# A change to a kernel

A Trainium2 kernel in raw Bass. Each change is traced through the code before it is run; then its result is given, and at the end why.

## The inputs

The reference program's inputs, by name, type and shape:

~~~text
L0_attn_x: float32 [4, 1024, 128]
L0_attn_ln_gamma: float32 [128]
L0_attn_ln_beta: float32 [128]
L0_attn_w_qkv: float32 [128, 384]
L0_attn_b_qkv: float32 [384]
L0_attn_w_out: float32 [128, 128]
L0_attn_b_out: float32 [128]
L0_ffn_W_fc: float32 [512, 128]
L0_ffn_W_proj: float32 [128, 512]
L1_attn_Wq: float32 [128, 128]
L1_attn_bq: float32 [128]
L1_attn_Wk: float32 [128, 128]
L1_attn_bk: float32 [128]
L1_attn_Wv: float32 [128, 128]
L1_attn_bv: float32 [128]
L1_attn_Wo: float32 [128, 128]
L1_attn_bo: float32 [128]
L1_ffn_cn_w1: float32 [128, 128]
L1_ffn_cn_b1: float32 [128]
L1_ffn_cn_w2: float32 [128, 64]
L1_ffn_cn_b2: float32 [64]
L1_ffn_cn_w3: float32 [64, 32]
L1_ffn_cn_b3: float32 [32]
L1_ffn_cn_w4: float32 [32, 1]
L1_ffn_cn_b4: float32 [1]
L1_ffn_gc_w1: float32 [128, 64]
L1_ffn_gc_b1: float32 [64]
L1_ffn_gc_w2: float32 [64, 32]
L1_ffn_gc_b2: float32 [32]
L1_ffn_gc_w3: float32 [32, 1]
L1_ffn_gc_b3: float32 [1]
L1_ffn_adaptive_range: float32 [1]
~~~

## The kernel

This version passes the check below. Parts that the changes do not touch are left out, as marked.

~~~python
from contextlib import ExitStack
import numpy as np
import concourse.bass as bass
from concourse import mybir
F32 = mybir.dt.float32
F32R = mybir.dt.float32r
BF16 = mybir.dt.bfloat16
I32 = mybir.dt.int32
ALU = mybir.AluOpType
ACT = mybir.ActivationFunctionType
AX = mybir.AxisListType
P = 128
B, T, C = 4, 1024, 128
# ... lines 14 to 16 left out
BT = T // P
HALF = 512
HT = HALF // P
G = 4
# ... lines 21 to 38 left out
H1, H2 = C // 2, C // 4
# ... lines 40 to 44 left out
COUPLING_LOADS = 23
# ... lines 46 to 69 left out
def by_columns(nc, out, weight, rows, start=True, stop=True):
    for c in range(0, P, COLUMN):
        ins = nc.tensor.matmul(out[c:c + COLUMN, :], weight[:, c:c + COLUMN], rows, start=start, stop=stop, tile_position=(0, c))
    return ins
class Chain:
    def __init__(self, eng, sem, base=0):
        self.eng, self.sem, self.base, self.n = eng, sem, base, 0
    def mark(self, ins):
        self.n += 1
        ins.then_inc(self.sem, 1)
    def wait(self):
        self.eng.wait_ge(self.sem, self.base + self.n)
    def after(self, ins):
        self.mark(ins)
        self.wait()
# ... lines 85 to 91 left out
RING = 4
# ... lines 93 to 108 left out
            "ident": sb("ident", [P, P]), "ident_bf": sb("ident_bf", [P, P], BF16),
            "mask_kq": sb("mask_kq", [P, P], BF16), "mask_qk": sb("mask_qk", [P, P], BF16),
            "x": sb("x", [P, NT, C]),
            "xn": sb("xn", [P, NT, C]),
# ... lines 113 to 116 left out
            "parts": [sb(f"parts{hf}", [P, 2, 2, HALF], F32R) for hf in range(2)],
# ... lines 118 to 173 left out
    for mask, sign in ((s["mask_kq"], 1), (s["mask_qk"], -1)):
# ... lines 175 to 177 left out
    for hf in range(2):
        tok = slice(T * (B - 1) + HALF * hf, T * (B - 1) + HALF * hf + HALF)
        for z, rows in enumerate((s["q_hl"][0], s["k_hl"][0])):
            sp.dma_start(rows[:, :, tok], s["parts"][hf][:, z, :, :].bitcast(F32)).then_inc(sems[hf], 16)
# ... lines 182 to 209 left out
        ins = pool.tensor_copy(s["vt"][b % 2][:, :, :, :, at:at + D].rearrange("p t g j d -> p (t g) j d"), by_head)
    return ins
def prologue(nc, a, s, x_t):
    M = 2 * B
    with ExitStack() as ctx:
        def sb(name, shape, dt=F32):
            return ctx.enter_context(nc.sbuf_tensor(f"p_{name}", shape, dt))
        def ps(name):
            return ctx.enter_context(nc.psum_tensor(f"p_{name}", [P, HALF], F32))
        sem = Semaphores(nc, s["ctx"], "p_")
# ... lines 220 to 231 left out
        parts, ext = s["early"] + s["parts"], s["ext"]
# ... lines 233 to 243 left out
        stored = [s[f"stored0{n}"] for n in range(4)]
        def h_t(m):
            return s["y"][:, HT * m:HT * m + HT, :].rearrange("p t c -> p (t c)")
        with nc.Block() as block:
            @block.sync
            def _(sp):
                for hf in range(2):
                    tiles = slice(HT * hf, HT * hf + HT)
# ... lines 252 to 316 left out
            def _(act):
# ... lines 318 to 337 left out
                for m in range(M):
# ... lines 339 to 341 left out
                    for z in range(2):
# ... lines 343 to 350 left out
                        nc.scalar.activation(square[hf][:, z, :], pq[hf][z][:, :], ACT.Square,
                                             bias=b_col[:, z:z + 1]).then_inc(squared, 1)
# ... lines 353 to 361 left out
            def _(dve):
# ... lines 363 to 444 left out
                for m in range(2, M):
# ... lines 446 to 450 left out
                    if m in (5, 6):
# ... lines 452 to 456 left out
                        for s2 in range(2):
                            dst, src, add = v_columns(misc, s["vt"][0], s["bv0"], hf, s2)
# ... lines 459 to 471 left out
            def _(pe):
# ... lines 473 to 480 left out
                        ins = nc.tensor.transpose(tr[m % 2][:, t * P:(t + 1) * P], hs[:, HT * m + t, :], s["ident"][:, :])
                    ins.then_inc(tr_ps, 1)
                def norms_of(m):
                    hf = m % 2
                    pe.wait_ge(squared, 2 * m + 2)
                    if m >= 2 and hf == 0:
                        pe.wait_ge(norm_in, m // 2)
                    for z in range(2):
                        at = 2 * KN * hf + KN * z
                        ins = nc.tensor.matmul(pn[at:at + KN, :], s["head_of"][:, :], square[hf][:, z, :],
                                               start=True, stop=True, tile_position=(0, at))
                    ins.then_inc(norm_ps, 1)
# ... lines 493 to 517 left out
                            ins = nc.tensor.transpose(misc[:, n * P:(n + 1) * P], fc[:, n, :], s["ident"][:, :])
# ... lines 519 to 521 left out
                            ins = nc.tensor.transpose(misc[:, n * P:(n + 1) * P], proj[:, n * P:(n + 1) * P], s["ident"][:, :])
# ... lines 523 to 531 left out
                nc.tensor.matmul(tr[0][0:1, 0:P], top[:, :], s["ident"][:, :], start=True, stop=True).then_inc(peak_turned, 1)
def first_row_maxima(nc, a, s):
    with ExitStack() as ctx:
        def sb(name, shape, dt=F32):
            return ctx.enter_context(nc.sbuf_tensor(f"m0_{name}", shape, dt))
        room = {
            "q_now": sb("q_now", [P, P], F32R)[:, :], "k_now": sb("k_now", [P, T], F32R)[:, :],
            "maxima": sb("maxima", [P, NT, H])[:, :, :], "base": sb("base", [P, BT, H])[:, :, :],
            "parts": sb("parts", [P, NT, P // H, H], BF16)[:, :, :, :], "rows": sb("rows", [3 * H, N])[:, :],
            "sc": [ctx.enter_context(nc.psum_tensor(f"m0_sc{n}", [P, T], F32))[:, :] for n in range(G)],
# ... lines 542 to 553 left out
def row_maxima(nc, a, s, layer, room):
    causal = layer == 1
    sem = Semaphores(nc, s["ctx"], f"m{layer}_")
    START = 1
    q_st, k_st = s["q_st"], s["k_st"]
    q_now, k_now, maxima, base, parts, rows, sc = (room[x] for x in ("q_now", "k_now", "maxima", "base", "parts", "rows", "sc"))
# ... lines 560 to 615 left out
    def dve_part(dve):
        if causal:
            dve.wait_ge(room["flagged"], room["flag_count"])
        with dve.If(dve.value_load(s["flag"][0:1, 0:1], min_val=0, max_val=1) > 0):
# ... lines 620 to 630 left out
            with dve.Fori(0, B) as b:
                for gp in range(2):
                    with dve.Fori(0, 2) as gs:
                        with dve.Fori(0, BT) as qt:
# ... lines 635 to 641 left out
                            for i in range(G):
                                source = sc[i]
                                if causal:
                                    source, done = masked, now * (2 * G - 1) + 2 * i + 1
# ... lines 646 to 660 left out
            for b in range(B):
                tiles = slice(b * BT, (b + 1) * BT)
# ... lines 663 to 678 left out
    work.update(stats=sb("stats", [P, HT, 6]), moments=sb("moments", [P, HT, 2]))
# ... lines 680 to 690 left out
        ins = nc.vector.tensor_scalar_add(work["var"][:, :], moments[:, :, 1], EPS)
    else:
        ins = root_step(nc, k - HT - 2, *(work[x][:, :] for x in ("var", "fix", "root", "rstd")))
# ... lines 694 to 696 left out
        ins = nc.vector.tensor_scalar(s["xs1"][:, HT * hf + n, :], s["x"][:, first + n, :], work["moments"][:, n, 0:1],
                                      work["rstd"][:, n:n + 1], ALU.subtract, ALU.mult)
    return ins
def side_fills():
    fills = []
    for b in range(B + 1):
        def fill(kind, batch, hf, *steps):
            fills.append((kind, batch, hf, [PER // 2 * b + at for at in steps]))
# ... lines 705 to 739 left out
def first_attention(nc, a, s, ctx, room):
    S = B * PER
# ... lines 742 to 758 left out
    sem = Semaphores(nc, s["ctx"], "a0_")
    q_st, k_st, vt, parts = s["q_st"], s["k_st"], s["vt"], s["parts"]
    probs = room["ring"]
    own, late = (t[:, :, :, :].bitcast(F32).rearrange("p z n t -> p (z n) t") for t in s["early"])
    hidden = [own[:, f, :] for f in range(FC)]
    on, xs1, norms = s["on"], s["xs1"], s["norms1"]
    turn = [late[:, n, :] for n in range(2)]
    recip = sb("recip", [P, HALF // 32, 2])
    mix = [late[:, 2 + hf, :].rearrange("p (t c) -> p t c", c=C) for hf in range(2)]
# ... lines 768 to 774 left out
    side_tiles = side[:, :].rearrange("p (t c) -> p t c", c=C)
# ... lines 776 to 778 left out
    side_ps, side_in, hid_rdy = sem("side_ps"), sem("side_in"), sem("hid_rdy")
    xs0_rdy, skip_rdy, spiked, th_rdy, gated = (sem(x) for x in ("xs0_rdy", "skip_rdy", "spiked", "th_rdy", "gated"))
    scaled, updated, ln1, xs1_rdy, scaled_w = (sem(x) for x in ("scaled", "updated", "ln1", "xs1_rdy", "scaled_w"))
    sq_rdy = sem("sq_rdy")
    stored = [s[f"stored1{hf}"] for hf in range(2)]
    def tiles(b, hf):
        return slice(BT * b + HT * hf, BT * b + HT * hf + HT)
# ... lines 786 to 804 left out
        for name, slots, wait in (("L0_attn_w_out", s["wo_x"], s["wo_in"]), ("L1_attn_Wo", s["wo_x1"], s["w1_in"])):
# ... lines 806 to 827 left out
    def act_part(act):
        for t in range(S):
            b, gp, qh, gs, kt = place(t)
            if t >= RING:
                act.wait_ge(pv_done, t - RING + 1)
            for pair in range(2):
                unit = 2 * t + pair
                act.wait_ge(scored, unit + 1)
                nc.scalar.activation(probs[t % RING][:, 2 * pair:2 * pair + 2, :], scores[unit % SLOTS][:, :, :],
                                     ACT.Exp).then_inc(expd, 1)
# ... lines 838 to 842 left out
    def pool_part(pool):
        def update(b, hf):
            pool.wait_ge(side_in, fill_index("mix", b, hf) + 1)
            pool.wait_ge(gated, 2 * b + hf + 1)
            pool.tensor_tensor(mix[hf][:, :, :], mix[hf][:, :, :], s["y"][:, tiles(b, hf), :], ALU.mult).then_inc(scaled, 1)
            pool.wait_ge(scaled, 2 * b + hf + 1)
            x = s["x"][:, tiles(b, hf), :]
            pool.tensor_tensor(x, x, mix[hf][:, :, :], ALU.add).then_inc(updated, 1)
        def skips(b):
            for hf in range(2):
                pool.wait_ge(xs0_rdy, 2 * b + hf + 1)
                skip = s["xn"][:, tiles(b, hf), :]
                pool.tensor_tensor(skip, skip, s["bo"][:, 0:1, :].broadcast_to([P, HT, C]), ALU.add).then_inc(skip_rdy, 1)
        def squares(b, hf):
            for f in range(FC):
                pool.wait_ge(side_in, fill_index("fc", b, (hf, f)) + 1)
                pool.tensor_tensor(hidden[f], hidden[f], hidden[f], ALU.mult).then_inc(hid_rdy, 1)
        def norm_squares(b, hf):
            for z in range(2):
                pool.wait_ge(side_in, fill_index("qk"[z], b, hf) + 1)
                if b > 0:
                    pool.wait_ge(side_in, fill_index("norm", b - 1, hf) + 1)
                high = parts[hf][:, z, 0, :].bitcast(F32)
                pool.tensor_tensor(square[hf][:, z, :], high, high, ALU.mult).then_inc(sq_rdy, 1)
# ... lines 867 to 880 left out
    def dve_part(dve):
# ... lines 882 to 913 left out
        def gate(b, hf):
            y = s["y"][:, tiles(b, hf), :]
            dve.wait_ge(th_rdy, 2 * b + hf + 1)
            nc.vector.scalar_tensor_tensor(y, th[hf][:, :, :], 1.0, y, ALU.add, ALU.mult).then_inc(gated, 1)
        def extra(b, r):
            if b == 0 and r == 9:
                dve.wait_ge(s["wo_in"], 16 * (G + 2))
                nc.vector.tensor_scalar_mul(s["wo_x"][:, :], s["wo_x"][:, :], GATE_SCALE)
                nc.vector.tensor_scalar_mul(s["bo"][:, 0, :], s["bo"][:, 0, :], GATE_SCALE).then_inc(scaled_w, 1)
            if b == 0 and r == 13:
                dve.wait_ge(s["w1_in"], 16 * (G + 6))
                nc.vector.tensor_scalar_mul(s["wo_x1"][:, :], s["wo_x1"][:, :], 0.5)
# ... lines 926 to 933 stand in the diff
                        ins = nc.vector.tensor_scalar(s["xn"][:, n, :], s["x"][:, n, :], s["mean"][:, n:n + 1],
                                                      s["skip_r"][:, n:n + 1], ALU.subtract, ALU.mult)
                    if r % 2 == 0:
# ... lines 937 to 943 left out
            for hf, at, own in ((1, 6, b - 1), (0, 29, b)):
                if 0 <= own < B and not (own == B - 1 and hf == 1):
# ... lines 946 to 951 left out
                    if r == at + 2:
                        norm1.wait()
                        normed_half(nc, s, work, first, hf).then_inc(xs1_rdy, 1)
        def evacuate(n, kind, b, hf):
            dve.wait_ge(side_ps, n + 1)
# ... lines 957 to 964 left out
            elif kind == "v0":
                if b >= 2:
                    dve.wait_ge(pv_done, PER * (b - 1))
                for s2 in range(2):
                    dst, src, add = v_columns(side, vt[b % 2], s["bv0"], hf, s2)
# ... lines 970 to 974 left out
                ins = nc.vector.tensor_tensor(mix[hf][:, :, :], side_tiles, s["xn"][:, tiles(b, hf), :], ALU.add)
# ... lines 976 to 981 left out
            elif kind in ("q", "k"):
                z = "qk".index(kind)
                bias = s["b_col1"][:, z:z + 1]
                high, low = parts[hf][:, z, 0, :], parts[hf][:, z, 1, :]
                if b == 0:
                    dve.wait_ge(s[f"stored0{2 + hf}"], 64)
                else:
                    dve.wait_ge(stored[hf], 32 * b)
# ... lines 990 to 993 left out
                ins = nc.vector.tensor_tensor(s["xn"][:, tiles(b, hf), :], side_tiles, s["bv1"][:, :, :], ALU.add)
# ... lines 995 to 1005 left out
    def pe_part(pe):
# ... lines 1007 to 1035 left out
        def piece_of(n, kind, b, hf, piece, pieces):
# ... lines 1037 to 1052 left out
            elif kind == "xt":
                pe.wait_ge(xs1_rdy, 2 * b + hf + 1)
                for t in range(HT):
                    ins = nc.tensor.transpose(side_tiles[:, t, :], xs1[:, HT * hf + t, :], s["ident"][:, :])
# ... lines 1057 to 1067 left out
            if piece == pieces - 1:
                ins.then_inc(side_ps, 1)
# ... lines 1070 to 1082 left out
def load_coupling_weights(sp, a, s):
# ... lines 1084 to 1092 left out
    for hf in range(2):
        wide, narrow = slice(H1 * hf, H1 * hf + H1), slice(H2 * hf, H2 * hf + H2)
        loads += [(cn["w3"][wide, narrow], a["L1_ffn_cn_w3"]), (cn["b2"][wide, :], column("L1_ffn_cn_b2"))]
    for q in range(P // H2):
        rows = slice(H2 * q, H2 * q + H2)
        loads += [(cn["w4"][rows, :], a["L1_ffn_cn_w4"]), (cn["b3"][rows, :], column("L1_ffn_cn_b3"))]
    assert len(loads) == COUPLING_LOADS
    for dst, src in loads:
        sp.dma_start(dst, src).then_inc(s["cn_in"], 16)
STREAMS = 2
# ... lines 1103 to 1111 stand in the diff
        return ctx.enter_context(nc.sbuf_tensor(f"n_{name}", shape, dt))
    sem = Semaphores(nc, s["ctx"], "n_")
    ROUNDS = STREAMS * CYCLES
    OWN = B - 1
    Q = P // 4
    w1, w2, w3, w4, b1, b2, b3, g1, g2, g3, gb1, gb2, scalars = (s["cn"][name] for name in (
        "w1", "w2", "w3", "w4", "b1", "b2", "b3", "g1", "g2", "g3", "gb1", "gb2", "scalars"))
    parts, on, xs1, norms = s["parts"], s["on"], s["xs1"], s["norms1"]
    w4_all, g3_all = sb("w4_all", [P, P]), sb("g3_all", [H2, P])
    half_b, sign, ranged = sb("half_b", [P, 2]), sb("sign", [P, 1]), sb("ranged", [P, 1])
    slope, lift, floor = sb("slope", [P, 1]), sb("lift", [P, 1]), sb("floor", [P, 1])
    above, inverse = sb("above", [P, 2]), sb("inverse", [P, 1])
    warm = sb("warm", [P, 2])
    mean = sb("mean", [P, B])
    u1, u2 = sb("gu1", [H1, B]), sb("gu2", [H2, B])
    gf, offset = sb("gf", [P, B]), sb("offset", [P, B])
    ring = room["ring"]
    h1 = [ring[0][:, 2 * k:2 * k + 2, :] for k in range(2)]
    h2, h3 = ring[1][:, 0:2, :], ring[1][:, 2, :]
# ... lines 1131 to 1137 stand in the diff
    top, peak = sb("top", [2 * KN, 1]), sb("peak", [1, 2 * KN])
    ps = pa, pb = room["ps"]
    layered, squashed = (sem.many(x, STREAMS) for x in ("layered", "squashed"))
    twisted = room["twisted"]
# ... lines 1142 to 1148 stand in the diff
    xt = s["y"][:, :, :].rearrange("p t c -> p (t c)")
    def state(b):
        return xt[:, T * b:T * b + T]
    def half(b, hf):
        return xt[:, T * b + HALF * hf:T * b + HALF * hf + HALF]
    def tiles(hf):
        return slice(BT * OWN + HT * hf, BT * OWN + HT * hf + HT)
    def by_tile(bank):
        return bank.rearrange("p (t c) -> p t c", c=C)
# ... lines 1158 to 1163 left out
    def ps_count(name):
        return SIDE_PS.index(name) + 1
    def act_count(name):
        return SIDE_ACT.index(name) + 1
    def dve_count(name):
        return SIDE_DVE.index(name) + 1
    attended = room["attended"]
    room["drained"] = (squashed[(ROUNDS - 1) % 2], squash_count(ROUNDS - 1, "t1"))
    def sp_part(sp):
# ... lines 1173 to 1177 left out
            sp.dma_start(s["q_st"][own, :, :].bitcast(F32), s["one_ext"].rearrange("(g j) t -> j g t", g=NG)).then_inc(ext_in, 16)
        for hf in range(2):
            sp.wait_ge(stored[hf], 32 * (B - 1))
        for gp in range(2):
# ... lines 1182 to 1191 stand in the diff
        sp.wait_ge(ext_in, 16 * 6)
    def pool_part(pool):
        def squares(hf):
            for z in range(2):
                pool.wait_ge(side_act, act_count(f"{'qk'[z]}3{hf}"))
                high = parts[hf][:, z, 0, :].bitcast(F32)
                pool.tensor_tensor(square[hf][:, z, :], high, high, ALU.mult).then_inc(sq_rdy, 1)
# ... lines 1199 to 1206 stand in the diff
    def act_part(act):
        def gelu(n, name, out, source, bias):
            z = n % 2
            nc.scalar.activation(out, source, ACT.Gelu, bias=bias[:, 0:1]).then_inc(squashed[z], 1)
        def first_layer(n, k):
            act.wait_ge(layered[n % 2], layer_count(n, f"w1b{k}"))
            gelu(n, f"g1b{k}", h1[k][:, :, :], ps[n % 2][:, 2 * k:2 * k + 2, :], b1)
        def second_layer(n):
            act.wait_ge(layered[n % 2], layer_count(n, "w2b1"))
            gelu(n, "g2", h2[:, :, :], ps[n % 2][:, 0:2, :], b2)
# ... lines 1217 to 1219 left out
        def couple(n, k):
            z = n % 2
            t = th[z][k][:, :, :]
            if k == 0:
                act.wait_ge(layered[z], layer_count(n, "w4"))
                if n < 2:
                    act.wait_ge(const, 2)
            nc.scalar.activation(t, ps[z][:, 2 * k:2 * k + 2, :], ACT.Tanh, bias=half_b[:, 0:1],
# ... lines 1228 to 1248 stand in the diff
            if k < 2:
                u, gb = ((u1, gb1), (u2, gb2))[k]
                nc.scalar.activation(u[:, cols], bank[0:u.shape[0], 0:2], ACT.Gelu, bias=gb[:, 0:1]).then_inc(gact, 1)
                return
            act.wait_ge(const, 2)
            nc.scalar.activation(gf[:, cols], bank[:, 0:2], ACT.Tanh, bias=half_b[:, 1:2], scale=0.5).then_inc(gact, 1)
            act.wait_ge(gact, 3 * z + 3)
            nc.scalar.activation(offset[:, cols], gf[:, cols], ACT.Identity, bias=floor[:, 0:1],
                                 scale=lift[:, 0:1]).then_inc(offs, 1)
        act.wait_ge(s["cn_in"], 16 * COUPLING_LOADS)
# ... lines 1259 to 1279 stand in the diff
            if n == 1:
# ... lines 1281 to 1304 stand in the diff
        def sums(hf):
            dve.wait_ge(side_act, act_count(f"xt3{hf}"))
            ch.mark(nc.vector.reduce_sum(s["xn_sums"][:, 2 * OWN + hf:2 * OWN + hf + 1], half(OWN, hf), axis=AX.X))
        def means(z):
            cols = slice(2 * z, 2 * z + 2)
            ch.after(nc.vector.reduce_sum(mean[:, cols], s["xn_sums"][:, 4 * z:4 * z + 4].rearrange("p (b t) -> p b t", b=2),
                                          axis=AX.X))
            nc.vector.tensor_scalar_mul(mean[:, cols], mean[:, cols], 1.0 / T).then_inc(mean_rdy, 1)
        def twist(n, k):
            z = n % 2
            out, t = state(2 * z + k), th[z][k][:, :, :].rearrange("p h t -> p (h t)")
            moved = change[k].rearrange("p h t -> p (h t)")
            if n < 2 and k == 0:
# ... lines 1318 to 1324 stand in the diff
                                                     out[src, :], ALU.add, ALU.mult)
            links.after(ins)
# ... lines 1327 to 1349 stand in the diff
        ins = nc.vector.tensor_tensor(mix[:, :, :], by_tile(pb[:, 1, :]), s["xn"][:, tiles(1), :], ALU.add)
        ins.then_inc(side_dve, 1)
        dve.wait_ge(side_dve, dve_count("mix31"))
        norm.after(nc.vector.tensor_tensor(mix[:, :, :], mix[:, :, :], s["y"][:, tiles(1), :], ALU.mult))
        norm.after(nc.vector.tensor_tensor(s["x"][:, tiles(1), :], s["x"][:, tiles(1), :], mix[:, :, :], ALU.add))
        for k in range(HALF_NORM_OPS):
# ... lines 1356 to 1366 stand in the diff
        twist(0, 0)
        flagged = Chain(dve, peaks)
# ... lines 1369 to 1375 stand in the diff
                dve.wait_ge(side_dve, dve_count("n31"))
                flagged.mark(nc.vector.reduce_max(top[:, :], norms[:, :], axis=AX.X))
        dve.wait_ge(peak_turned, 1)
        flagged.after(nc.vector.tensor_copy(peak[:, :], pb[0:1, 3, 0:2 * KN]))
        flagged.after(nc.vector.tensor_tensor(peak[:, 0:H], peak[:, 0:H], peak[:, KN:KN + H], ALU.mult))
        flagged.after(nc.vector.reduce_max(peak[:, H:H + 1], peak[:, 0:H], axis=AX.X))
# ... lines 1382 to 1385 left out
        dve.wait_ge(*room["drained"])
        nc.vector.memset(room["o_ps"], 0.0).then_inc(room["o_clear"], 1)
        twist(ROUNDS - 1, 1)
    def pe_part(pe):
        def first_layer(n, k):
            z = n % 2
            if n >= 2:
                pe.wait_ge(twisted[z], batch_count(n - 2, k))
            for hf in range(2):
                ins = nc.tensor.matmul(ps[z][:, 2 * k + hf, :], w1[:, :], half(2 * z + k, hf), start=True, stop=True)
            ins.then_inc(layered[z], 1)
        def second_layer(n, k):
            z = n % 2
            pe.wait_ge(squashed[z], squash_count(n, f"g1b{k}"))
            for hf in range(2):
                ins = nc.tensor.matmul(ps[z][H1 * hf:H1 * hf + H1, k, :], w2[:, :], h1[k][:, hf, :],
                                       start=True, stop=True, tile_position=(0, H1 * hf))
            ins.then_inc(layered[z], 1)
# ... lines 1404 to 1410 left out
        def last_layer(n):
            z = n % 2
            pe.wait_ge(squashed[z], squash_count(n, "g3"))
            if n == 0:
                pe.wait_ge(const, 2)
            if n == 1:
                pe.wait_ge(gact, 6)
# ... lines 1418 to 1422 left out
        def global_layer(z, k, bank):
            cols = slice(2 * z, 2 * z + 2)
            if k == 0:
                pe.wait_ge(mean_rdy, z + 1)
            else:
                pe.wait_ge(gact, 3 * z + k)
            if k == 2:
# ... lines 1430 to 1448 stand in the diff
                ins = nc.tensor.matmul(bank[KN * z:KN * z + KN, :], s["head_of"][:, :], square[hf][:, z, :],
                                       start=True, stop=True, tile_position=(0, KN * z))
            ins.then_inc(side_ps, 1)
        pe.wait_ge(s["cn_in"], 16 * COUPLING_LOADS)
        pe.wait_ge(*attended["side_in"])
        pe.wait_ge(*attended["slots"][1])
# ... lines 1455 to 1489 stand in the diff
                    pe.wait_ge(side_dve, dve_count("n31"))
                last_layer(n - 1)
# ... lines 1492 to 1504 stand in the diff
                pe.wait_ge(peaks, 1)
                nc.tensor.matmul(pb[0:1, 3, 0:2 * KN], top[:, :], s["ident"][0:2 * KN, 0:2 * KN], start=True,
                                 stop=True).then_inc(peak_turned, 1)
            third_layer(n)
            if n == 1:
                global_layer(1, 1, pb[:, 3, :])
                global_layer(1, 2, pb[:, 3, :])
        pe.wait_ge(peaks, 2)
# ... lines 1513 to 1519 left out
def causal_steps():
    steps = []
    for gp in range(2):
        for qh in range(2):
# ... lines 1524 to 1531 left out
            for n, (pieces, masked) in enumerate(blocks):
                steps.append((gp, qh, pieces, masked, n == 0, n == len(blocks) - 1))
    return steps
def second_fills(per):
    fills = []
    for b in range(B + 1):
# ... lines 1538 to 1543 stand in the diff
        if b < B:
            fill("z", b, 0, 6)
            fill("z", b, 1, 7)
            fill("mix", b, 0, 15)
    return fills
def second_attention(nc, a, s, out_t, ctx, room):
    plan = causal_steps()
    PER1 = len(plan)
    S = B * PER1
# ... lines 1553 to 1568 left out
    sem = Semaphores(nc, s["ctx"], "a1_")
    q_st, k_st, vt, on = s["q_st"], s["k_st"], s["vt"], s["on"]
    probs = room["ring"]
    turn = [s["ext"][0][:, HALF * n:HALF * n + HALF] for n in range(2)]
# ... lines 1573 to 1579 stand in the diff
    staged = s["staged"][1]
    scored, expd, pv_done, masked = sem("scored"), sem("expd"), sem("pv_done"), sem("masked")
    o_clear, o_free, end_link, on_rdy = room["o_clear"], sem("o_free"), sem("end_link"), sem("on_rdy")
    side_ps, side_in, th_rdy, gated = sem("side_ps"), sem("side_in"), sem("th_rdy"), sem("gated")
# ... lines 1584 to 1586 left out
    kept = sem.many("kept", 2)
    def tiles(b, hf):
        return slice(BT * b + HT * hf, BT * b + HT * hf + HT)
# ... lines 1590 to 1592 left out
    def sp_part(sp):
# ... lines 1594 to 1597 left out
        def keep(b, hf):
            sp.wait_ge(updated, 2 * b + hf + 1)
            sp.dma_start(out_t[:, tiles(b, hf), :], s["x"][:, tiles(b, hf), :]).then_inc(kept[hf], 16)
        for hf in range(2):
# ... lines 1602 to 1610 left out
        for k in range(2):
            sp.wait_ge(tailed[k], 1)
            sp.dma_start(out_t[:, tail_tiles(k), :], s["x"][:, tail_tiles(k), :]).then_inc(kept[k], 16)
        sp.wait_ge(kept[0], 16 * (B + 1))
        sp.wait_ge(kept[1], 16 * B)
    def act_part(act):
        for t in range(S):
            b, r = divmod(t, PER1)
            if t == 2:
                act.wait_ge(twisted[0], 2 * CYCLES)
            if t >= RING:
                act.wait_ge(pv_done, t - RING + 1)
            for pair in range(2):
                unit = 2 * t + pair
                act.wait_ge(scored, unit + 1)
                nc.scalar.activation(probs[t % RING][:, 2 * pair:2 * pair + 2, :],
                                     scores[unit % SLOTS][:, :, :], ACT.Exp).then_inc(expd, 1)
            for hf in range(2):
                if r == TANH_AT[hf]:
# ... lines 1630 to 1632 left out
                    nc.scalar.activation(th[hf][:, :, :], s["y"][:, tiles(b, hf), :], ACT.Tanh, scale=0.5).then_inc(th_rdy, 1)
    def pool_part(pool):
        def update(b, hf):
            pool.wait_ge(side_in, fill_index("mix", b, hf) + 1)
            pool.wait_ge(gated, 2 * b + hf + 1)
            pool.tensor_tensor(mix[hf][:, :, :], mix[hf][:, :, :], s["y"][:, tiles(b, hf), :], ALU.mult).then_inc(scaled, 1)
            pool.wait_ge(scaled, 2 * b + hf + 1)
            x = s["x"][:, tiles(b, hf), :]
            pool.tensor_tensor(x, x, mix[hf][:, :, :], ALU.add).then_inc(updated, 1)
# ... lines 1642 to 1651 left out
        for t in range(S):
# ... lines 1653 to 1661 left out
            if b == B - 1 and r == 24:
                pool.wait_ge(gated, 2 * B)
                pool.tensor_tensor(mix[1][:, :, :], s["y"][:, tiles(b, 1), :], s["bo"][:, 1:2, :].broadcast_to([P, HT, C]),
                                   ALU.mult).then_inc(lifted, 1)
                pool.wait_ge(lifted, 1)
                x = s["x"][:, tiles(b, 1), :]
                pool.tensor_tensor(x, x, mix[1][:, :, :], ALU.add).then_inc(lifted, 1)
# ... lines 1669 to 1672 left out
        pool.tensor_tensor(x, x, mix[1][:, 0:2, :], ALU.add).then_inc(tailed[0], 1)
    def dve_part(dve):
        ends = Chain(dve, end_link)
        def lift(e):
# ... lines 1677 to 1691 left out
        def evacuate(n, kind, b, hf):
            dve.wait_ge(side_ps, n + 1)
            if kind == "v":
                nc.vector.tensor_tensor(s["xn"][:, tiles(b, hf), :], side_tiles, s["bv1"][:, :, :], ALU.add).then_inc(side_in, 1)
            elif kind == "z":
                nc.vector.tensor_copy(s["y"][:, tiles(b, hf), :], side_tiles).then_inc(side_in, 1)
            elif kind == "mix":
                if b > 0:
                    dve.wait_ge(updated, 2 * (b - 1) + hf + 1)
                nc.vector.tensor_tensor(mix[hf][:, :, :], side_tiles, s["bo"][:, 1:2, :].broadcast_to([P, HT, C]),
                                        ALU.add).then_inc(side_in, 1)
# ... lines 1703 to 1711 left out
        def gain(k):
# ... lines 1713 to 1716 left out
            nc.vector.tensor_tensor(mix[1][:, 2 * k:2 * k + 2, :], banks, s["y"][:, tail_tiles(k), :], ALU.mult).then_inc(gained, 1)
# ... lines 1718 to 1739 left out
        nc.vector.tensor_tensor(x, x, mix[1][:, 2:4, :], ALU.add).then_inc(tailed[1], 1)
    def pe_part(pe):
        def score(t):
# ... lines 1743 to 1748 left out
            for unit in (2 * t, 2 * t + 1):
                if unit >= SLOTS:
                    pe.wait_ge(expd, unit - SLOTS + 1)
                elif unit == SLOTS - 1:
                    pe.wait_ge(*room["freed"][0])
# ... lines 1754 to 1802 left out
        def piece_of(n, kind, b, hf, piece, pieces):
            if piece == 0:
                pe.wait_ge(side_in, n)
            if kind == "z":
                pe.wait_ge(twisted[b // 2], 2 * (CYCLES - 1) + b % 2 + 1)
                for t in range(HT):
                    ins = nc.tensor.transpose(side_tiles[:, t, :], s["y"][:, BT * b + HT * hf + t, :], s["ident"][:, :])
# ... lines 1810 to 1816 stand in the diff
                    ins = by_columns(nc, side_tiles[:, t, :], on[hf][:, t * P:(t + 1) * P], s["wo_x1"][:, :])
            if piece == pieces - 1:
                ins.then_inc(side_ps, 1)
        for pair in range(LAST):
# ... lines 1821 to 1837 left out
def attentions(nc, a, s, out_t):
    with ExitStack() as ctx:
        def sb(name, shape, dt=F32):
            return ctx.enter_context(nc.sbuf_tensor(f"c_{name}", shape, dt))
        sem = Semaphores(nc, s["ctx"], "c_")
        ring = sb("ring", [P, RING * G, HALF])
        flat = ring[:, :, :].rearrange("p n t -> p (n t)")
# ... lines 1845 to 1851 stand in the diff
        }
        at = N + NT * P // 2
        room.update({
            "rows": flat[0:3 * H, 0:N], "allowed": flat[:, at:at + 2 * T - P],
            "parts": flat[:, N:at].bitcast(BF16).rearrange("p (n r h) -> p n r h", r=P // H, h=H),
            "q_now": sb("q_now", [P, P], F32R)[:, :], "k_now": s["parts"][0][:, 0, :, :].rearrange("p n t -> p (n t)"), "masked": s["ext"][1][:, :],
# ... lines 1858 to 1917 left out
    for name, value in [(n, inputs[n]) for n in _INS] + list(position_rows().items()):
# ... lines 1919 to 1925 left out
~~~

## The check

Each version is built for the chip and then run in the instruction-level simulator with its race detector on. The run must end, and the outputs must be finite and agree with the reference within bounds. A version can fail by a data race, a semaphore race, a deadlock, NaN or inf, wrong values, a read of memory that it has not written, or a refusal by the build. The simulator fills memory that was never written with NaN and refuses most reads of bytes that still belong to an earlier tile.

## Change 1, to the kernel above

~~~diff
--- before.py
+++ after.py
@@ -926,8 +926,10 @@
                 nc.vector.tensor_scalar_mul(s["bo"][:, 1, :], s["bo"][:, 1, :], 0.5)
                 nc.vector.tensor_scalar_mul(s["w1"][:, 0, :], s["w1"][:, 0, :], SCALE)
                 nc.vector.tensor_scalar_mul(s["b_col1"][:, 0:1], s["b_col1"][:, 0:1], SCALE).then_inc(scaled_w, 1)
-            if b > 0 and r == 1:
+            if b > 0 and r == (0 if b == B else 1):
                 gate(b - 1, 1)
+            if b == 1 and r == 3:
+                room["constants"](dve)
             if b < B:
                 if 1 <= r <= HT:
                     for n in (BT * b + 2 * r - 2, BT * b + 2 * r - 1):
@@ -1103,9 +1105,9 @@
 TINY = 1.0e-12
 LAYERS = ("w1b0", "w1b1", "w2b0", "w2b1", "w3", "w4")
 SQUASHES = ("g1b0", "g1b1", "g2", "g3", "t0", "t1")
-SIDE_PS = ("xt30", "mix31", "q30", "k30", "xt31", "v30", "n30", "q31", "k31", "n31")
-SIDE_ACT = ("xt30", "q30", "k30", "xt31", "raw_q31", "q31", "raw_k31", "k31")
-SIDE_DVE = ("mix31", "q30", "k30", "v30", "n30", "n31")
+SIDE_PS = ("xt30", "mix31", "q30", "k30", "xt31", "n30", "q31", "k31", "n31")
+SIDE_ACT = ("xt30", "raw_q30", "q30", "raw_k30", "k30", "xt31", "raw_q31", "q31", "raw_k31", "k31")
+SIDE_DVE = ("mix31", "n30", "n31")
 FLAG_OPS = 5
 def middle(nc, a, s, ctx, room):
     def sb(name, shape, dt=F32):
@@ -1131,7 +1133,7 @@
     th = [[ring[2][:, 2 * k:2 * k + 2, :] for k in range(2)], room["th1"]]
     change = [s["early"][0][:, k, :, :].bitcast(F32) for k in range(2)]
     late = s["early"][1][:, :, :, :].bitcast(F32).rearrange("p z n t -> p (z n) t")
-    mix, xt31 = late[:, 0, :].rearrange("p (t c) -> p t c", c=C), room["xt31"]
+    mix, kept = late[:, 0, :].rearrange("p (t c) -> p t c", c=C), room["kept"]
     raw = [late[:, 2 + z, :] for z in range(2)]
     square = [s["ext"][0][:, HALF * hf:HALF * hf + HALF].bitcast(BF16).rearrange("p (z t) -> p z t", z=2) for hf in range(2)]
     work = half_norm_tiles(sb)
@@ -1142,7 +1144,7 @@
     side_ps, side_act, side_dve = sem("side_ps"), sem("side_act"), sem("side_dve")
     const, mean_rdy, gps, gact, offs = (sem(x) for x in ("const", "mean_rdy", "gps", "gact", "offs"))
     chain, twist_link, norm1 = sem("chain"), sem("twist_link"), sem("norm1")
-    peaks, low_rdy = room["flagged"], sem("low_rdy")
+    peaks, low_rdy, const_link = room["flagged"], sem("low_rdy"), sem("const_link")
     xs1_rdy, saved, sq_rdy, peak_turned = (sem(x) for x in ("xs1_rdy", "saved", "sq_rdy", "peak_turned"))
     ext_in = sem("ext_in")
     stored = [s[f"stored1{hf}"] for hf in range(2)]
@@ -1182,10 +1184,7 @@
             load_pair(sp, s, 1, 0, gp, s["staged"][1][gp])
         for hf in range(2):
             for z in range(2):
-                if hf == 0:
-                    sp.wait_ge(side_dve, dve_count(f"{'qk'[z]}30"))
-                else:
-                    sp.wait_ge(low_rdy, z + 1)
+                sp.wait_ge(low_rdy, 2 * hf + z + 1)
                 rows = (s["q_hl"][1], s["k_hl"][1])[z]
                 tok = slice(T * OWN + HALF * hf, T * OWN + HALF * hf + HALF)
                 sp.dma_start(rows[:, :, tok], parts[hf][:, z, :, :].bitcast(F32)).then_inc(stored[hf], 16)
@@ -1199,8 +1198,10 @@
         pool.wait_ge(*attended["pv_done"])
         pool.wait_ge(*attended["side_in"])
         squares(0)
+        pool.wait_ge(xs1_rdy, 1)
+        pool.tensor_copy(kept[0], half(OWN, 0)).then_inc(saved, 1)
         pool.wait_ge(side_act, act_count("xt31"))
-        pool.tensor_copy(xt31, half(OWN, 1)).then_inc(saved, 1)
+        pool.tensor_copy(kept[1], half(OWN, 1)).then_inc(saved, 1)
         for b in range(2):
             spread(pool, s, b)
         squares(1)
@@ -1228,21 +1229,16 @@
                                  scale=0.5).then_inc(squashed[z], 1)
         def turned_in(hf):
             act.wait_ge(side_ps, ps_count(f"xt3{hf}"))
-            nc.scalar.copy(half(OWN, hf), pb[:, 0, :]).then_inc(side_act, 1)
-        def high(z, hf, bank):
+            nc.scalar.copy(half(OWN, hf), pb[:, (0, 3)[hf], :]).then_inc(side_act, 1)
+        def copy_and_high(z, hf, bank):
             act.wait_ge(side_ps, ps_count(f"{'qk'[z]}3{hf}"))
             if z == 0:
                 act.wait_ge(stored[hf], 32 * OWN)
-            nc.scalar.activation(parts[hf][:, z, 0, :], bank, ACT.Identity,
-                                 bias=s["b_col1"][:, z:z + 1]).then_inc(side_act, 1)
-        def copy_and_high(z):
-            bank = ps[z][:, 3, :]
-            act.wait_ge(side_ps, ps_count(f"{'qk'[z]}31"))
-            if z == 0:
-                act.wait_ge(stored[1], 32 * OWN)
+            if hf == 1:
+                act.wait_ge(low_rdy, z + 1)
             bias = s["b_col1"][:, z:z + 1]
             nc.scalar.activation(raw[z], bank, ACT.Identity, bias=bias).then_inc(side_act, 1)
-            nc.scalar.activation(parts[1][:, z, 0, :], bank, ACT.Identity, bias=bias).then_inc(side_act, 1)
+            nc.scalar.activation(parts[hf][:, z, 0, :], bank, ACT.Identity, bias=bias).then_inc(side_act, 1)
         def global_layer(z, k, bank):
             cols = slice(2 * z, 2 * z + 2)
             act.wait_ge(gps, 3 * z + k + 1)
@@ -1259,21 +1255,23 @@
         nc.scalar.activation(warm[:, :], scalars[:, 0:2], ACT.Gelu)
         first_layer(0, 0)
         turned_in(0)
-        global_layer(0, 0, pb[:, 1, :])
         first_layer(0, 1)
-        high(0, 0, pb[:, 2, :])
-        global_layer(0, 1, pb[:, 1, :])
+        copy_and_high(0, 0, pb[:, 2, :])
         second_layer(0)
-        high(1, 0, pb[:, 3, :])
+        global_layer(0, 0, pa[:, 3, :])
+        copy_and_high(1, 0, pb[:, 3, :])
         for n in range(1, ROUNDS):
             third_layer(n - 1)
             if n == 1:
-                global_layer(0, 2, pb[:, 1, :])
-                turned_in(1)
+                global_layer(0, 1, pa[:, 3, :])
             if n == 2:
                 global_layer(1, 2, pb[:, 3, :])
             first_layer(n, 0)
+            if n == 1:
+                global_layer(0, 2, pa[:, 3, :])
             couple(n - 1, 0)
+            if n == 1:
+                turned_in(1)
             couple(n - 1, 1)
             first_layer(n, 1)
             second_layer(n)
@@ -1281,24 +1279,37 @@
                 global_layer(1, 0, pb[:, 3, :])
                 global_layer(1, 1, pb[:, 3, :])
             if n in (2, 3):
-                copy_and_high(n - 2)
+                copy_and_high(n - 2, 1, ps[n % 2][:, 3, :])
         third_layer(ROUNDS - 1)
+        nc.scalar.activation(warm[:, :], half_b[:, :], ACT.Exp)
         couple(ROUNDS - 1, 0)
         couple(ROUNDS - 1, 1)
-        nc.scalar.activation(warm[:, :], half_b[:, :], ACT.Exp)
+    def constants(dve):
+        ch = Chain(dve, const_link)
+        dve.wait_ge(s["cn_in"], 16 * COUPLING_LOADS)
+        nc.vector.tensor_copy(g3_all[:, :], g3[:, :].broadcast_to([H2, P])).then_inc(const, 1)
+        for q, value in enumerate((1.0, -1.0, -1.0, 1.0)):
+            ch.mark(nc.vector.memset(sign[Q * q:Q * q + Q, :], value))
+        ch.after(nc.vector.tensor_scalar_mul(ranged[:, :], scalars[:, 2:3], 0.3))
+        ch.mark(nc.vector.tensor_scalar(above[:, 0:1], ranged[:, :], TINY, None, ALU.max))
+        ch.mark(nc.vector.tensor_scalar(above[:, 1:2], ranged[:, :], -TINY, None, ALU.min))
+        ch.after(nc.vector.tensor_scalar(ranged[:, :], ranged[:, :], 0.0, None, ALU.is_ge))
+        ch.after(nc.vector.tensor_tensor(above[:, 0:1], above[:, 0:1], above[:, 1:2], ALU.subtract))
+        ch.after(nc.vector.scalar_tensor_tensor(ranged[:, :], above[:, 0:1], ranged[:, :], above[:, 1:2], ALU.mult, ALU.add))
+        ch.after(nc.vector.reciprocal(inverse[:, :], ranged[:, :]))
+        ch.mark(nc.vector.tensor_tensor(slope[:, :], ranged[:, :], sign[:, :], ALU.mult))
+        ch.mark(nc.vector.tensor_scalar_mul(floor[:, :], inverse[:, :], 0.1))
+        ch.after(nc.vector.tensor_tensor(lift[:, :], inverse[:, :], scalars[:, 2:3], ALU.mult))
+        nc.vector.tensor_scalar_mul(lift[:, :], lift[:, :], 0.7)
+        nc.vector.tensor_copy(w4_all[:, :], w4[:, :].broadcast_to([P, P]))
+        nc.vector.tensor_scalar_mul(half_b[:, :], scalars[:, 0:2], 0.5).then_inc(const, 1)
+    room["constants"] = constants
     def dve_part(dve):
         ch, links, norm = Chain(dve, chain), Chain(dve, twist_link), Chain(dve, norm1)
-        def low(z, hf, bank):
+        def low(z, hf):
             dve.wait_ge(side_act, act_count(f"{'qk'[z]}3{hf}"))
-            nc.vector.scalar_tensor_tensor(parts[hf][:, z, 1, :], bank, s["b_col1"][:, z:z + 1],
-                                           parts[hf][:, z, 0, :].bitcast(F32), ALU.add, ALU.subtract).then_inc(side_dve, 1)
-        def low31(z):
-            dve.wait_ge(side_act, act_count(f"{'qk'[z]}31"))
-            nc.vector.tensor_tensor(parts[1][:, z, 1, :], raw[z], parts[1][:, z, 0, :].bitcast(F32),
+            nc.vector.tensor_tensor(parts[hf][:, z, 1, :], raw[z], parts[hf][:, z, 0, :].bitcast(F32),
                                     ALU.subtract).then_inc(low_rdy, 1)
-        def values(hf, bank):
-            dve.wait_ge(side_ps, ps_count(f"v3{hf}"))
-            nc.vector.tensor_tensor(s["xn"][:, tiles(hf), :], by_tile(bank), s["bv1"][:, :, :], ALU.add).then_inc(side_dve, 1)
         def norm_peak(hf, bank):
             dve.wait_ge(side_ps, ps_count(f"n3{hf}"))
             nc.vector.reduce_max(norms[:, 2 * OWN + hf:2 * OWN + hf + 1], bank[0:2 * KN, :], axis=AX.X).then_inc(side_dve, 1)
@@ -1318,7 +1329,7 @@
                 dve.wait_ge(offs, z + 1)
             dve.wait_ge(squashed[z], squash_count(n, f"t{k}"))
             if n == 1 and k == 1:
-                dve.wait_ge(saved, 1)
+                dve.wait_ge(saved, 2)
             low_half, high_half = slice(0, P // 2), slice(P // 2, P)
             for dst, src in ((low_half, high_half), (high_half, low_half)):
                 ins = nc.vector.scalar_tensor_tensor(moved[dst, :], t[src, :], offset[src, 2 * z + k:2 * z + k + 1],
@@ -1327,23 +1338,6 @@
             nc.vector.scalar_tensor_tensor(out, moved, slope[:, 0:1], out, ALU.mult, ALU.add).then_inc(twisted[z], 1)
         dve.wait_ge(*attended["side_in"])
         means(0)
-        dve.wait_ge(s["cn_in"], 16 * COUPLING_LOADS)
-        nc.vector.tensor_copy(g3_all[:, :], g3[:, :].broadcast_to([H2, P])).then_inc(const, 1)
-        for q, value in enumerate((1.0, -1.0, -1.0, 1.0)):
-            ch.mark(nc.vector.memset(sign[Q * q:Q * q + Q, :], value))
-        ch.after(nc.vector.tensor_scalar_mul(ranged[:, :], scalars[:, 2:3], 0.3))
-        ch.mark(nc.vector.tensor_scalar(above[:, 0:1], ranged[:, :], TINY, None, ALU.max))
-        ch.mark(nc.vector.tensor_scalar(above[:, 1:2], ranged[:, :], -TINY, None, ALU.min))
-        ch.after(nc.vector.tensor_scalar(ranged[:, :], ranged[:, :], 0.0, None, ALU.is_ge))
-        ch.after(nc.vector.tensor_tensor(above[:, 0:1], above[:, 0:1], above[:, 1:2], ALU.subtract))
-        ch.after(nc.vector.scalar_tensor_tensor(ranged[:, :], above[:, 0:1], ranged[:, :], above[:, 1:2], ALU.mult, ALU.add))
-        ch.after(nc.vector.reciprocal(inverse[:, :], ranged[:, :]))
-        ch.mark(nc.vector.tensor_tensor(slope[:, :], ranged[:, :], sign[:, :], ALU.mult))
-        ch.mark(nc.vector.tensor_scalar_mul(floor[:, :], inverse[:, :], 0.1))
-        ch.after(nc.vector.tensor_tensor(lift[:, :], inverse[:, :], scalars[:, 2:3], ALU.mult))
-        nc.vector.tensor_scalar_mul(lift[:, :], lift[:, :], 0.7)
-        nc.vector.tensor_copy(w4_all[:, :], w4[:, :].broadcast_to([P, P]))
-        nc.vector.tensor_scalar_mul(half_b[:, :], scalars[:, 0:2], 0.5).then_inc(const, 1)
         dve.wait_ge(*attended["skip_rdy"])
         dve.wait_ge(*attended["gated"])
         dve.wait_ge(side_ps, ps_count("mix31"))
@@ -1356,11 +1350,10 @@
             half_norm_op(nc, norm, s, work, BT * OWN + HT, k)
         norm.wait()
         normed_half(nc, s, work, BT * OWN + HT, 1).then_inc(xs1_rdy, 1)
-        low(0, 0, pb[:, 2, :])
-        low(1, 0, pb[:, 3, :])
         sums(0)
-        values(0, pb[:, 2, :])
-        norm_peak(0, pb[:, 3, :])
+        low(0, 0)
+        low(1, 0)
+        norm_peak(0, pb[:, 2, :])
         sums(1)
         ch.wait()
         means(1)
@@ -1369,7 +1362,7 @@
         for n in range(2, ROUNDS):
             twist(n - 2, 1)
             if n in (3, 4):
-                low31(n - 3)
+                low(n - 3, 1)
             twist(n - 1, 0)
             if n == ROUNDS - 2:
                 norm_peak(1, pa[:, 3, :])
@@ -1430,19 +1423,14 @@
                 pe.wait_ge(const, 1)
             weight, rows, width = ((g1, mean, H1), (g2, u1, H2), (g3_all, u2, P))[k]
             nc.tensor.matmul(bank[0:width, 0:2], weight[:, :], rows[:, cols], start=True, stop=True).then_inc(gps, 1)
-        def turn_in(hf):
+        def turn_in(hf, bank):
             if hf == 1:
                 pe.wait_ge(xs1_rdy, 1)
             for t in range(HT):
-                ins = nc.tensor.transpose(pb[:, 0, t * P:(t + 1) * P], xs1[:, HT * hf + t, :], s["ident"][:, :])
+                ins = nc.tensor.transpose(bank[:, t * P:(t + 1) * P], xs1[:, HT * hf + t, :], s["ident"][:, :])
             ins.then_inc(side_ps, 1)
         def rows_of(z, hf, source, bank):
             nc.tensor.matmul(bank, s["w1"][:, z, :], source, start=True, stop=True).then_inc(side_ps, 1)
-        def values(hf, source, bank):
-            for t in range(HT):
-                ins = nc.tensor.matmul(bank[:, t * C:(t + 1) * C], source[:, t * P:(t + 1) * P], s["w1"][:, 2, :],
-                                       start=True, stop=True)
-            ins.then_inc(side_ps, 1)
         def norms_of(hf, bank):
             pe.wait_ge(sq_rdy, 2 * hf + 2)
             for z in range(2):
@@ -1455,35 +1443,34 @@
         first_layer(0, 0)
         pe.wait_ge(*attended["xs1_rdy"])
         pe.wait_ge(*attended["slots"][2])
-        turn_in(0)
-        first_layer(0, 1)
+        turn_in(0, pb[:, 0, :])
         pe.wait_ge(*attended["on_rdy"])
         for t in range(HT):
             ins = nc.tensor.matmul(pb[:, 1, t * C:(t + 1) * C], on[1][:, t * P:(t + 1) * P], s["wo_x"][:, :],
                                    start=True, stop=True)
         ins.then_inc(side_ps, 1)
+        first_layer(0, 1)
         second_layer(0, 0)
-        pe.wait_ge(side_dve, dve_count("mix31"))
-        global_layer(0, 0, pb[:, 1, :])
         pe.wait_ge(side_act, act_count("xt30"))
         rows_of(0, 0, half(OWN, 0), pb[:, 2, :])
-        global_layer(0, 1, pb[:, 1, :])
         second_layer(0, 1)
+        global_layer(0, 0, pa[:, 3, :])
         rows_of(1, 0, half(OWN, 0), pb[:, 3, :])
         third_layer(0)
-        global_layer(0, 2, pb[:, 1, :])
-        turn_in(1)
+        global_layer(0, 1, pa[:, 3, :])
+        pe.wait_ge(side_dve, dve_count("mix31"))
+        first_layer(1, 0)
+        global_layer(0, 2, pa[:, 3, :])
+        pe.wait_ge(gact, 3)
         last_layer(0)
+        pe.wait_ge(side_act, act_count("k30"))
+        turn_in(1, pb[:, 3, :])
+        norms_of(0, pb[:, 2, :])
+        second_layer(1, 0)
         pe.wait_ge(side_act, act_count("xt31"))
-        pe.wait_ge(gact, 3)
         for n in range(1, ROUNDS):
-            first_layer(n, 0)
-            if n == 1:
-                pe.wait_ge(side_dve, dve_count("q30"))
-                values(0, half(OWN, 0), pb[:, 2, :])
-                pe.wait_ge(side_dve, dve_count("k30"))
-                norms_of(0, pb[:, 3, :])
-            else:
+            if n > 1:
+                first_layer(n, 0)
                 if n in (3, 4):
                     pe.wait_ge(side_act, act_count(f"{'qk'[n - 3]}31"))
                 if n == ROUNDS - 1:
@@ -1492,13 +1479,14 @@
             if n == 1:
                 pe.wait_ge(side_dve, dve_count("n30"))
             first_layer(n, 1)
-            second_layer(n, 0)
+            if n > 1:
+                second_layer(n, 0)
             second_layer(n, 1)
             if n == 1:
                 global_layer(1, 0, pb[:, 3, :])
             if n in (2, 3):
-                pe.wait_ge(saved, 1)
-                rows_of(n - 2, 1, xt31, ps[n % 2][:, 3, :])
+                pe.wait_ge(saved, 2)
+                rows_of(n - 2, 1, kept[1], ps[n % 2][:, 3, :])
             if n == 4:
                 norms_of(1, pa[:, 3, :])
             if n == ROUNDS - 1:
@@ -1538,6 +1526,7 @@
         def fill(kind, batch, hf, *pairs):
             fills.append((kind, batch, hf, [per // 2 * b + at for at in pairs]))
         if b == 0:
+            fill("v", B - 1, 0, 2)
             fill("v", B - 1, 1, 3)
         if 0 < b < B:
             fill("mix", b - 1, 1, 4)
@@ -1573,7 +1562,7 @@
     recip = sb("recip", [P, HALF // 32, 2])
     mix = [s["ext"][1][:, HALF * hf:HALF * hf + HALF].rearrange("p (t c) -> p t c", c=C) for hf in range(2)]
     th = [s["xs1"][:, HT * hf:HT * hf + HT, :] for hf in range(2)]
-    twisted, xt31 = room["twisted"], room["xt31"]
+    twisted, kept_xt = room["twisted"], room["kept"]
     scores, o_ps, side = room["scores"], room["o_ps"], room["side"]
     side_tiles = side[:, :].rearrange("p (t c) -> p t c", c=C)
     tail_banks = [scores[t // 2][:, t % 2, 0:C] for t in range(HT)]
@@ -1810,7 +1799,7 @@
             elif kind == "v":
                 pe.wait_ge(*room["freed"][1])
                 for t in range(HT):
-                    ins = by_columns(nc, side_tiles[:, t, :], xt31[:, t * P:(t + 1) * P], s["w1"][:, 2, :])
+                    ins = by_columns(nc, side_tiles[:, t, :], kept_xt[hf][:, t * P:(t + 1) * P], s["w1"][:, 2, :])
             else:
                 pe.wait_ge(on_rdy, 2 * b + hf + 1)
                 for t in range(HT):
@@ -1845,7 +1834,7 @@
         late = s["early"][1][:, :, :, :].bitcast(F32).rearrange("p z n t -> p (z n) t")
         ps = [ctx.enter_context(nc.psum_tensor(f"c_ps{z}", [P, 4, HALF], F32))[:, :, :] for z in range(2)]
         room = {
-            "ring": [ring[:, G * n:G * n + G, :] for n in range(RING)], "xt31": late[:, 1, :], "ps": ps,
+            "ring": [ring[:, G * n:G * n + G, :] for n in range(RING)], "kept": [late[:, hf, :] for hf in range(2)], "ps": ps,
             "scores": [ps[0][:, 0:2, :], ps[0][:, 2:4, :], ps[1][:, 0:2, :]], "o_ps": ps[1][:, 2, :], "side": ps[1][:, 3, :],
             "th1": [sb(f"th1{k}", [P, 2, HALF])[:, :, :] for k in range(2)], "o_clear": sem("o_clear"), "twisted": sem.many("twisted", 2),
             "flagged": sem("flagged"), "flag_count": FLAG_OPS,
~~~

### Trace

1. The diff in order.
- `extra`: `gate(b - 1, 1)` fires at r = 0 when b == B; `room["constants"](dve)` runs at b = 1, r = 3.
- Tables: `SIDE_PS` loses v30, `SIDE_ACT` gains raw_q30/raw_k30, `SIDE_DVE` shrinks to three. `LAYERS` and `SQUASHES` are unchanged.
- `xt31` becomes `kept[0]`, `kept[1]` (late 0 and 1); `const_link` is new.
- SP: `low_rdy` waits 1..4. Pool: a second `saved` copy.
- ACT: `copy_and_high` for both halves, turned_in(1) from pb bank 3, global layers of z = 0 in pa bank 3, Exp warm-up earlier.
- DVE: constants moved out, `low` for both halves, `values` gone, `saved` 2.
- PE: prologue reordered; `first_layer(1, 0)` and `second_layer(1, 0)` hoisted out of round 1.
- Second attention: a "v" fill for half 0, reading `kept_xt[hf]`.

2. Side counts. PE issues xt30, mix31, q30, k30, xt31, n30, q31, k31, n31, which equals `SIDE_PS` 1..9. ACT issues xt30, raw_q30, q30, raw_k30, k30, xt31, raw_q31, q31, raw_k31, k31, equal to `SIDE_ACT` 1..10. DVE increments `side_dve` for mix31, n30, n31. All three tables agree with their engines.

3. Does `raw[0]` (late 2), now written in round 0, race with the first attention's `mix[0]`? ACT waits for q30 on `side_ps`; before q30 PE passed `pe.wait_ge(*attended["xs1_rdy"])`. The norm's own wait on `updated` and the count in `attended` are left out, so nothing printed shows a fault. For half 1, `act.wait_ge(low_rdy, z + 1)` orders the second write of `raw[z]` after DVE's first read.

4. Does `kept[0]` clobber `mix`, also late 0? Pool executes `pool.wait_ge(xs1_rdy, 1)`; DVE reaches that increment only after both `norm.after` operations on `mix`. The source half(OWN, 0) was written by ACT as xt30, and `squares(0)` waited for k30, a later ACT count. `twist(1, 1)` overwrites state(3) only after `saved` 2. These accesses are ordered.

5. Constants. They read `s["cn"]` after `cn_in` 16*23 and write private `n_` tiles. The place where SP issues those loads is left out. const goes 1 then 2 as before, and dependent pairs keep `ch.after`, on `const_link`. The call needs `room["constants"]` set before the closure runs; the assembly lines are left out.

6. PSUM in stream 0. `first_layer(0, 1)` writes pa banks 2 and 3; `second_layer(0, 1)` waits for g1b1, so ACT has read both before `global_layer(0, 0, pa[:, 3, :])`. The next two global layers wait for gact 1 and 2, and `pe.wait_ge(gact, 3)` precedes `last_layer(0)`. Bank 3 is safe against the printed accesses; third_layer's bank is left out.

7. PSUM in stream 1. `first_layer(1, 0)` writes pb banks 0 and 1 after side_act xt30 and side_dve mix31. The wait for k30 releases banks 2 and 3 before xt31 enters bank 3 and n30 enters bank 2. Then side_act xt31 and side_dve n30 precede `first_layer(1, 1)`, which writes pb banks 2 and 3. Overwriting is therefore ordered against the earlier readers.

8. Does the hoist keep the `layered` counts? `LAYERS = ("w1b0", "w1b1", "w2b0", "w2b1", "w3", "w4")`. Stream 0, round 0: first_layer(0, 0) gives 1, first_layer(0, 1) gives 2, second_layer(0, 0) gives 3, second_layer(0, 1) gives 4, then w3 is 5 and w4 is 6. This matches. Stream 1, round 1, by PE's new order: `first_layer(1, 0)` gives layered[1] = 1; `second_layer(1, 0)` ends in `ins.then_inc(layered[z], 1)` and gives 2; only inside the loop does `first_layer(1, 1)` give 3; `second_layer(1, 1)` gives 4. Thus w2b0 takes the place of w1b1.

9. Who waits for 2? ACT's `first_layer(1, 1)` executes `act.wait_ge(layered[n % 2], layer_count(n, f"w1b{k}"))`. The body of `layer_count` is left out, but it takes these names, and the old PE order w1b0, w1b1, w2b0 matched the tuple; by position w1b1 is 2 in the stream's first round. That value is reached by second_layer(1, 0), before PE issues first_layer(1, 1). ACT may then read `ps[1][:, 2:4, :]`, pb banks 2 and 3, for its Gelu.

10. Does another wait on ACT order that read after the matmuls? Between are global_layer(0, 2) on gps 3, couple(0, 0) on w4 of stream 0, turned_in(1) on side_ps xt31, and couple(0, 1). Each depends on PE work issued before first_layer(1, 1). PE itself must still wait for side_act xt31 and DVE's n30, and neither waits for ACT's Gelu. Nothing orders PE's writes of banks 2 and 3 against ACT's read. DVE's norm_peak(0) read of bank 2 is likewise unordered with that ACT read, and the Trainium skill's PSUM page says two engines on one bank and quadrant collide, reads against reads included.

11. Is this a semaphore race instead? Both increments come from PE matmuls, and the skill's TensorE page says MATMULs start and complete in program order, so value 2 always means second_layer(1, 0). It is a deterministic count for the wrong producer. The later rounds, e.g. n = 3, issue first_layer(3, 0), first_layer(3, 1), second_layer(3, 0): counts 7, 8, 9, in tuple order. After round 1's second_layer(1, 1) the count is 4, so w2b1, w3 and w4 agree again. No hang follows: g1b1 still arrives, merely too early.

12. Remaining places. The "v" fills at b = 0 use `kept_xt[hf]`, late 0 and 1, saved with copies that DVE's twist(1, 1) waited for. The early Exp reads half_b after const 2 was already waited for in couple. SP's `low_rdy` 1..4 match four `low` calls in order.

13. Weighing: the mismatch of step 8 occurs in every schedule, and the race detector should meet ACT's read of pb banks 2 and 3 unordered with PE's writes. Wrong values would follow from the same fault, but later. The hidden layer_count and the unseen coupling loads are the main uncertainty. The forecast is a data race.

Verdict before the run: it fails with a data race (chance of passing: 5 in 100).

### Result

The version failed with a data race.

~~~text
PsumBankConflict: PSUM bank conflict (core 0): Activation READ(c_ps1) and the earlier DVE READ(c_ps1) both use PSUM bank 6, partitions 0-31, and nothing orders them: the earlier instruction is DVE instruction #726 and engine Activation is only synchronized with DVE instructions through #722.
Prior Instruction I-5127 : DVE TensorReduce wait:S[n_side_ps]>=6 out=[dt.float32@norms1_set+6:[[8, 64], [1, 1]]] in=[dt.float32@c_ps1_set+1024:[[2048, 64], [1, 512]]] op=AluOpType.max axis=AxisListType.X  update:S[n_side_dve]++1
Current Instruction I-3296 : ACT Activation wait:S[n_layered1]>=2 out=[dt.float32@c_ring_set+1024:[[8192, 128], [1, 1024]]] in=[dt.float32@c_ps1_set+1024:[[2048, 128], [1, 1024]], dt.float32@cn_b1_set:[[1, 128], [1, 1]], 1, 0] func=ActivationFunctionType.Gelu  update:S[n_squashed1]++1
~~~

## Trying a fix

Steps 8 to 10 found it: ACT's wait `n_layered1>=2` is satisfied by the hoisted `second_layer(1, 0)`, so I-3296 reads bank 6, pb bank 2, unordered with DVE #726, `norm_peak(0)`. That Gelu must wait for `first_layer(1, 1)`'s increment, the third; the hoist can stay.

~~~diff
--- before.py
+++ after.py
@@ -1211,5 +1211,5 @@
             nc.scalar.activation(out, source, ACT.Gelu, bias=bias[:, 0:1]).then_inc(squashed[z], 1)
         def first_layer(n, k):
-            act.wait_ge(layered[n % 2], layer_count(n, f"w1b{k}"))
+            act.wait_ge(layered[n % 2], layer_count(n, "w2b0" if n == 1 and k == 1 else f"w1b{k}"))
             gelu(n, f"g1b{k}", h1[k][:, :, :], ps[n % 2][:, 2 * k:2 * k + 2, :], b1)
         def second_layer(n):
~~~

The Gelu should wait for 3, which PE reaches only after side_dve n30 and its writes of banks 2 and 3, so both conflicts close. PE and DVE need nothing from that Gelu before then, so no cycle appears. The fourth count and later ones are unchanged. The hidden body of `layer_count`, and faults later in the second attention's new fill, remain the risk. Chance of passing: 82 in 100.

The patched version passed the check.

The run confirms that waiting for the third count clears the reported conflict and that no other fault was hidden behind it in the simulator; the patched version was not run on a chip. The patch cures the fault and keeps both hoists. It relies on the left-out `layer_count` giving 3 for w2b0, as the tuple's order suggests. `LAYERS` still lists w1b1 second, so the exception lives in ACT's wait alone.

## Why change 1 failed

The deciding rule comes from the code: a wait for a count passes at whichever increment reaches it, so that increment must come from the step that the wait names, or from one ordered after it. Before the change `second_layer(n, 0)` followed `first_layer(n, 1)`, which in round 1 itself followed the n30 wait, so ACT was held behind both. A run on a chip could go wrong too: nothing stops the Gelu from taking leftover bank contents, and colliding reads by two engines raise an error and mostly return wrong data.

The trace in hindsight. The forecast of a data race was right. Steps 8 and 9 decided it, and step 10 named the reported pair.

Step 13 expected the detector to meet ACT's read against PE's writes. The message reports another pair, the two reads by DVE and ACT; the unordered writes that step 13 describes were a real part of the same fault.

The doubt of steps 9 and 13 about `layer_count` is settled for w1b1 by the printed wait value. Steps 3, 5 and 6 rested partly on left-out lines (the `attended` counts, the coupling loads and the assembly, third_layer's bank). The patched version keeps those places and passes the simulator.

To carry over. When a matmul step that increments a shared counting semaphore is hoisted past another, recount the semaphore against the order table its waiters use. Then check which earlier readers of the bank the prematurely released wait no longer covers, reads by another engine included.
